# A change to a kernel

A Trainium2 kernel in Tile for eight cores. Each change is traced through the code before it is run; then its result is given, and at the end why.

## The reference

~~~python
import numpy as np
import jax
import jax.numpy as jnp
def _softmax(x, axis=-1):
    return jax.nn.softmax(x, axis=axis)
def _gelu(x):
    return jax.nn.gelu(x, approximate=True)
def _silu(x):
    return jax.nn.silu(x)
def _sigmoid(x):
    return jax.nn.sigmoid(x)
def _layernorm(x, axis=-1, eps=1e-05):
    m = jnp.mean(x, axis=axis, keepdims=True)
    v = jnp.var(x, axis=axis, keepdims=True)
    return (x - m) / jnp.sqrt(v + eps)
def _scatter_add(tgt, idx, src, axis=0):
    return tgt.at[idx].add(src)
def _segment_sum(src, seg, n):
    return jax.ops.segment_sum(src, seg, n)
kernel_name = 'mk_xattn_seq_d1_seqx_r2_2a8985'
def setup_float32(seed: int=0):
    np.random.seed(seed)
    _w = jnp.asarray
    def _rec_inputs():
        import jax
        import jax.numpy as jnp
        _rk = jax.random.key(0)
        x = -0.000125 + 0.9999 * jax.random.normal(jax.random.fold_in(_rk, 1), (8, 1024, 1024), jnp.float32)
        _lenS = 1024 - jax.random.randint(jax.random.fold_in(_rk, 7), (8,), 0, max(1, 1024 // 4) + 1, jnp.int32)
        _lenS2 = 64 - jax.random.randint(jax.random.fold_in(_rk, 8), (8,), 0, max(1, 64 // 4) + 1, jnp.int32)
        _ctx_1024P = jax.random.normal(jax.random.fold_in(_rk, 11), (8, 16, 512), jnp.float32)
        _ctx_1024c = jax.random.dirichlet(jax.random.fold_in(_rk, 511), 0.3 * jnp.ones((16,), jnp.float32), (8, 64))
        _ctx_1024t = jnp.einsum('bsk,bkd->bsd', _ctx_1024c, _ctx_1024P)
        _ctx_1024t = _ctx_1024t * jax.lax.rsqrt(jnp.mean(jnp.square(_ctx_1024t)) + 1e-12) * 0.953939
        ctx_1024 = 4.13588e-05 + 0.999923 * (_ctx_1024t + 0.3 * jax.random.normal(jax.random.fold_in(_rk, 611), (8, 64, 512), jnp.float32))
        return (x, ctx_1024)
    x, ctx_1024 = _rec_inputs()
    def _L0_xattn_setup():
        import jax, jax.numpy as jnp
        import numpy as np
        EPS = 1e-06
        def _rmsnorm(x, w):
            var = jnp.mean(jnp.square(x), axis=-1, keepdims=True)
            return x * jax.lax.rsqrt(var + EPS) * w
        key = jax.random.key(0)
        ks = jax.random.split(key, 6)
        B, N, M = (4, 2048, 1024)
        d_model, memory_dim = (1024, 512)
        hidden_states = jax.random.normal(ks[0], (B, N, d_model), dtype=jnp.float32)
        memory = jax.random.normal(ks[1], (B, M, memory_dim), dtype=jnp.float32)
        W_mem = jax.random.normal(ks[2], (d_model, memory_dim), dtype=jnp.float32) / np.sqrt(memory_dim)
        W_gate = jax.random.normal(ks[3], (d_model, 2 * d_model), dtype=jnp.float32) / np.sqrt(2 * d_model)
        b_gate = jax.random.normal(ks[4], (d_model,), dtype=jnp.float32) * 0.01
        norm_w = jnp.ones((d_model,), dtype=jnp.float32)
        return {'hidden_states': hidden_states, 'memory': memory, 'W_mem': W_mem, 'W_gate': W_gate, 'b_gate': b_gate, 'norm_w': norm_w}
    _L0_xattn_all = _L0_xattn_setup()
    _L0_xattn_in = {k: v for k, v in _L0_xattn_all.items() if k in ('W_mem', 'W_gate', 'b_gate', 'norm_w')}
    del _L0_xattn_all
    return {'x': x, 'ctx_1024': ctx_1024, 'L0_xattn_W_mem': _L0_xattn_in['W_mem'], 'L0_xattn_W_gate': _L0_xattn_in['W_gate'], 'L0_xattn_b_gate': _L0_xattn_in['b_gate'], 'L0_xattn_norm_w': _L0_xattn_in['norm_w']}
def reference_float32(x, ctx_1024, L0_xattn_W_mem, L0_xattn_W_gate, L0_xattn_b_gate, L0_xattn_norm_w):
    import jax
    import jax.numpy as jnp
    def _L0_xattn_ref(hidden_states, memory, W_mem, W_gate, b_gate, norm_w):
        import jax, jax.numpy as jnp
        import numpy as np
        EPS = 1e-06
        def _rmsnorm(x, w):
            var = jnp.mean(jnp.square(x), axis=-1, keepdims=True)
            return x * jax.lax.rsqrt(var + EPS) * w
        D = hidden_states.shape[-1]
        memory_proj = jnp.einsum('bme,de->bmd', memory, W_mem)
        scores = jnp.einsum('bnd,bmd->bnm', hidden_states, memory_proj) / jnp.sqrt(jnp.float32(D))
        attn = jax.nn.softmax(scores, axis=-1)
        memory_context = jnp.einsum('bnm,bmd->bnd', attn, memory_proj)
        gate_input = jnp.concatenate([hidden_states, memory_context], axis=-1)
        gate = jax.nn.sigmoid(jnp.einsum('bnf,df->bnd', gate_input, W_gate) + b_gate)
        fused = hidden_states + gate * memory_context
        return _rmsnorm(fused, norm_w)
    x = _L0_xattn_ref(x, ctx_1024, L0_xattn_W_mem, L0_xattn_W_gate, L0_xattn_b_gate, L0_xattn_norm_w)
    return x
def setup_inputs():
    return {k: jnp.asarray(v).astype(jnp.bfloat16) for k, v in setup_float32(0).items()}
def reference(**inputs):
    out = reference_float32(**{k: v.astype(jnp.float32) for k, v in inputs.items()})
    return jax.tree.map(lambda v: v.astype(jnp.bfloat16), out)
~~~

## The kernel

This version passes the check below.

~~~python
import concourse.bass as bass
from concourse import masks, mybir
from concourse.libnrt import get_dma_mask_from_physical, logical_to_physical_core_id
ALL = ("core_a", "core_b", "hbm")
BF = mybir.dt.bfloat16
F32 = mybir.dt.float32
I32 = mybir.dt.int32
ET = mybir.EngineType
AF = mybir.ActivationFunctionType
ALU = mybir.AluOpType
AX = mybir.AxisListType
EPS = 1e-6
CUT = 512
ORDER = (1, 2, 4, 5, 6, 3, 7)
GROUPS = (((1,), (2,), (4,), (5,), (6,), (3,), (7,)), ((1,), (2, 4), (5, 6), (3,), (7,)))
MW_ROWS = (slice(0, 64), slice(64, 128))
MP_ROWS = (slice(64, 128), slice(0, 64))
def input_shard_spec():
    return {
        "x": (ALL, None, None),
        "ctx_1024": ("core_a", None, None),
        "L0_xattn_W_mem": (("core_b", "hbm"), None),
        "L0_xattn_W_gate": ("hbm", None),
        "L0_xattn_b_gate": ("hbm",),
    }
def _peers(arm):
    base = arm.logical - arm.logical % 8
    found = []
    for q in range(8):
        phys = logical_to_physical_core_id(base + q, arm.node_id_4)
        found.append((q, phys, get_dma_mask_from_physical(arm.pa.phys, phys)))
    return found
def _split_masks(peers, n):
    return {q: ((1 << n) - 1) << (n * i) for i, (q, _, _) in enumerate(peers)}
def _single_masks(peers):
    taken = 0
    masks_of = {}
    for q, _, mask in sorted(peers, key=lambda p: bin(p[2]).count("1")):
        free = mask & ~taken
        masks_of[q] = free & -free
        taken |= masks_of[q]
    return [masks_of[q] for q, _, _ in peers]
def _halve(mask):
    bits = [1 << b for b in range(16) if mask >> b & 1]
    return sum(bits[::2]), sum(bits[1::2])
def kernel(tc, ins, outs):
    nc = tc.nc
    x, ctx = ins["x"], ins["ctx_1024"]
    w_mem, w_gate = ins["L0_xattn_W_mem"], ins["L0_xattn_W_gate"]
    b_gate, norm_w = ins["L0_xattn_b_gate"], ins["L0_xattn_norm_w"]
    out = outs[0]
    with (
        tc.sbuf_pool(name="keep", bufs=1) as keep,
        tc.sbuf_pool(name="work", bufs=2) as work,
        tc.psum_pool(name="psum", bufs=1) as psum,
    ):
        def tile(shape, name, dt=BF):
            return keep.tile(shape, dt, name=name)
        lands = [[tile([128, 1024], f"land{t}_{r}") for r in range(1, 8)] for t in range(8)]
        w1t = [tile([128, 4, 8, 128], f"w1t{g}") for g in range(2)]
        mp_own = tile([128, 2, 256], "mp_own")
        mp_far = tile([128, 6, 256], "mp_far")
        mwmp = tile([128, 1024], "mwmp")
        ident = tile([128, 128], "ident")
        warm = tile([128, 128], "warm")
        wms = tile([128, 2, 512], "wms")
        cx = tile([128, 2, 512], "cx")
        w2 = tile([128, 2, 1024], "w2")
        xs = [tile([128, 1024], f"x{t}") for t in range(2)]
        w1 = [keep.tile([128, 1024], BF, tag="ld", bufs=8, name=f"w1_{k}") for k in range(4)]
        bb = tile([128, 256], "bb")
        wb = tile([128, 1024], "wb")
        w2t = tile([128, 8, 256], "w2t")
        wms_t = tile([128, 4, 256], "wms_t")
        cx_t = tile([128, 4, 256], "cx_t")
        power_of = tile([128, 1], "power_of", F32)
        mp_o = tile([128, 8, 64], "mp_o")
        word = tile([128, 1], "word")
        said = tile([128, 1], "said")
        heard = [tile([128, 1], f"heard{k}") for k in range(3)]
        mp_p = tile([128, 4, 2, 64], "mp_p")
        p_mw = tile([64, 4, 256], "p_mw")
        def bank(tag, shape, dt, name):
            return psum.tile(shape, dt, tag=tag, bufs={"g": 4, "mc": 2}.get(tag, 1), name=name)
        with tc.manual_schedule(), tc.collective(
            replica_groups=[list(range(8))],
            shared_outs=[mp_far[:], mwmp[:], w1t[1][:]] + [h[:] for h in heard] + [l[:] for ls in lands for l in ls],
            sems=7 + len(GROUPS[0]) + 2 * len(GROUPS[1]),
        ) as cc:
            def exchange(width, n, dst, src, sem, alone=False):
                for arm in tc.SwitchCoreId([ET.Pool], n=128):
                    me = arm.logical % 8
                    first = me // width * width
                    peers = _peers(arm)[first:first + width]
                    if alone:
                        peers = [p for p in peers if p[0] != me]
                    own = _split_masks(peers, n)
                    cc.remote_dma_fused([
                        bass.RemoteDMATransfer(
                            dma_engine_mask=own[q],
                            src=src(q, me),
                            dst=bass.Dst(dst(me, q), rid=arm.pa.rid, pnc=phys % 8, write_sem=sem.sem),
                        )
                        for q, phys, _ in peers
                    ])
                cc.wait_inc(sem, n * (width - alone), acquire=[dst(0, 0) if width == 2 else dst(None, 0)])
            def share_w1(c):
                cols = slice(2 * c, 2 * c + 2)
                exchange(2, 16, lambda me, q: w1t[1][:, cols], lambda q, me: w1t[0][:, cols], cc.sems[2 + c], alone=True)
            def transposes(pt, src, n, base=0):
                for f in range(n):
                    nc.tensor.transpose(pt[:, f, :], src[:, (base + f) * 128:(base + f + 1) * 128], ident[:])
            nc.vector.memset(warm[:], 0.0)
            masks.make_identity(nc, ident[:])
            nc.gpsimd.memset(power_of[:], -0.5)
            cxr = ctx[:, :, :].rearrange("b m e -> (b m) e").rearrange("(j p) e -> p j e", p=128)
            wmr = w_mem[:, :].rearrange("(c p) e -> p c e", p=128)
            nc.sync.dma_start(out=cx[:, 0, :], in_=cxr[:, 0, :])
            nc.scalar.dma_start(out=cx[:, 1, :], in_=cxr[:, 1, :])
            nc.sync.dma_start(out=wms[:, 0, :], in_=wmr[:, 0, :])
            nc.scalar.dma_start(out=wms[:, 1, :], in_=wmr[:, 1, :])
            nc.scalar.dma_start(out=xs[0][:], in_=x[0, 0:128, :])
            def load_w1(k):
                nc.sync.dma_start(out=w1[k][:], in_=w_gate[k * 128:(k + 1) * 128, 0:1024])
            load_w1(0)
            load_w1(1)
            pid = nc.sync.partition_id()
            slot = nc.sync.snap(((pid >> 1) & 1) * 256)
            hi, lo = (pid >> 1) & 1, pid & 1
            near = [nc.sync.snap(1024 + a * 512 + b * 256) for a in (hi, 1 - hi) for b in (lo, 1 - lo)]
            for d, cols in enumerate(near):
                nc.sync.dma_start(out=w2[:, :, 256 * d:256 * d + 256], in_=w_gate[bass.ds(slot, 256), bass.ds(cols, 256)].rearrange("(c p) d -> p c d", p=128))
            pid = nc.vector.partition_id()
            col0 = nc.vector.snap((pid & 3) * 64)
            half0 = nc.vector.snap((pid & 1) * 512)
            half1 = nc.vector.snap(512 - (pid & 1) * 512)
            hi, lo = (pid >> 1) & 1, pid & 1
            chunks = [nc.vector.snap(a * 4 + b * 2) for a in (hi, 1 - hi) for b in (lo, 1 - lo)]
            block0 = nc.vector.snap((pid & 1) * 4)
            block1 = nc.vector.snap(4 - (pid & 1) * 4)
            pid = nc.scalar.partition_id()
            mine = nc.scalar.snap((pid & 1) * 512)
            other = nc.scalar.snap(512 - (pid & 1) * 512)
            def spin(n):
                pw = bank("sc", [128, 128], F32, "pw")
                for _ in range(n):
                    nc.tensor.matmul(pw[:], warm[:], warm[:], start=True, stop=True)
            spin(19)
            for c in range(2):
                pt = bank("g", [128, 4, 128], BF, "pt")
                transposes(pt, cx[:, c, :], 4)
                nc.vector.tensor_copy(cx_t[:, :, c * 128:(c + 1) * 128], pt[:])
            for c in range(2):
                pt = bank("mc", [128, 4, 128], BF, "pt")
                transposes(pt, wms[:, c, :], 4)
                nc.vector.tensor_scalar(wms_t[:, :, c * 128:(c + 1) * 128], pt[:], 0.5, None, ALU.mult)
            for c in range(2):
                pm = bank("g", [128, 256], F32, "pm")
                for e in range(4):
                    nc.tensor.matmul(pm[:], wms_t[:, e, c * 128:(c + 1) * 128], cx_t[:, e, :], start=(e == 0), stop=(e == 3))
                (nc.vector.tensor_copy, nc.scalar.copy)[c](mp_own[:, c, :], pm[:])
            def place_of(me, q):
                if me is None:
                    return mp_far[:]
                d = (me ^ q) & 3
                return mp_far[:, 2 * d - 2:2 * d, :]
            exchange(4, 4, place_of, lambda q, me: mp_own[:], cc.sems[0], alone=True)
            def turn_w1(k):
                pt = bank("mc" if k == 1 else "g", [128, 8, 128], BF, "pt")
                transposes(pt, w1[k], 8)
                (nc.vector.tensor_copy if k % 2 else nc.scalar.copy)(w1t[0][:, k, :, :], pt[:])
            turn_w1(0)
            nc.gpsimd.memset(bb[:, 0:1], 0.0)
            nc.sync.dma_start(out=bb[:], in_=b_gate[bass.ds(slot, 256)].partition_broadcast(128))
            for k in range(2, 4):
                nc.gpsimd.memset(w1[k][:, 0:1], 0.0)
                load_w1(k)
            def transpose_x(t):
                pt = bank("tr", [128, 8, 128], BF, "pt")
                transposes(pt, xs[t], 8)
                xt = work.tile([128, 8, 128], BF, name="xt")
                (nc.scalar.copy if t else nc.vector.tensor_copy)(xt[:], pt[:])
                return xt
            xt = transpose_x(0)
            turn_w1(1)
            share_w1(0)
            nc.gpsimd.memset(xs[1][:, 0:1], 0.0)
            nc.sync.dma_start(out=xs[1][:], in_=x[0, 128:256, :])
            def scores(xt):
                ps = bank("sc", [128, 64], F32, "ps")
                for f in range(8):
                    nc.tensor.matmul(ps[:], xt[:, f, :], mp_o[:, f, :], start=(f == 0), stop=(f == 7))
                return ps
            def peak(ps):
                nm = work.tile([128, 1], F32, name="nm")
                nc.vector.tensor_reduce(nm[:], ps[:], AX.X, ALU.max, negate=True)
                return nm
            def power(ps, nm):
                pe = work.tile([128, 64], F32, name="pe")
                sm = work.tile([128, 1], F32, name="sm")
                nc.scalar.activation(pe[:], ps[:], AF.Exp, bias=nm[:], accum_out=sm[:])
                return pe, sm
            def invert(sm):
                rs = work.tile([128, 1], F32, name="rs")
                nc.vector.reciprocal(rs[:], sm[:])
                return rs
            def share(pe, rs, first=False):
                at = work.tile([128, 2, 64], BF, name="at")
                twice = pe[:].unsqueeze(1).to_broadcast([128, 2, 64])
                if first:
                    nc.vector.tensor_scalar(at[:], twice, rs[:], None, ALU.mult)
                else:
                    nc.scalar.mul(at[:], twice, rs[:])
                return at
            def turn(at):
                pa = bank("sc", [128, 128], BF, "pa")
                nc.tensor.transpose(pa[:], at[:].rearrange("p a b -> p (a b)"), ident[:])
                return pa
            def settle(pa):
                att = work.tile([128, 128], BF, name="att")
                nc.vector.tensor_copy(att[:], pa[:])
                return att
            def gate(pg, xt, h, fs):
                for f in fs:
                    nc.tensor.matmul(pg[:], xt[:, f, :], w1t[h][:, :, f, :], start=(f == 0), stop=False)
            def contexts(pgs, att):
                pcs = []
                for h in range(2):
                    s = slice(512 * h, 512 * h + 512)
                    rows = MW_ROWS[h]
                    nc.tensor.matmul(pgs[h][:].rearrange("p a b -> p (a b)"), att[rows, :], mwmp[rows, s], start=False, stop=True)
                    pc = bank("mc", [128, 512], F32, "pc")
                    rows = MP_ROWS[h]
                    nc.tensor.matmul(pc[:], att[rows, :], mwmp[rows, s], start=True, stop=True)
                    pcs.append(pc)
                return pcs
            def fuse(t, pgs, pcs, ps):
                fu = work.tile([128, 1024], BF, name="fu")
                u = work.tile([128, 1024], BF, name="u")
                sq = work.tile([128, 1024], BF, name="sq", bufs=1)
                ssq = work.tile([128, 2], F32, name="ssq")
                fw = work.tile([128, 1024], BF, name="fw")
                v = work.tile([128, 1], F32, name="v")
                rstd = work.tile([128, 1], F32, name="rstd")
                ths, at = [], None
                for h in range(2):
                    th = work.tile([128, 512], BF, name="th")
                    nc.scalar.activation(th[:], pgs[h][:].rearrange("p a b -> p (a b)"), AF.Tanh, scale=0.5)
                    ths.append(th)
                for h in range(2):
                    nc.vector.scalar_tensor_tensor(u[:, 512 * h:512 * h + 512], ths[h][:], 1.0, pcs[h][:], ALU.add, ALU.mult)
                lo, hi = slice(0, CUT), slice(CUT, 1024)
                nc.vector.tensor_tensor(fu[:, 0:512], u[:, 0:512], xs[t][:, bass.ds(half0, 512)], ALU.add)
                nc.gpsimd.tensor_tensor(fw[:, 0:512], fu[:, 0:512], wb[:, 0:512], ALU.mult)
                nc.vector.tensor_tensor(fu[:, 512:1024], u[:, 512:1024], xs[t][:, bass.ds(half1, 512)], ALU.add)
                nc.scalar.activation(sq[:, lo], fu[:, lo], AF.Square, scale=1.0 / 32.0, accum_out=ssq[:, 0:1])
                if ps is not None:
                    pe, sm = power(ps, peak(ps))
                nc.vector.scalar_tensor_tensor(sq[:, hi], fu[:, hi], 1.0 / 1024.0, fu[:, hi], ALU.mult, ALU.mult, accum_out=ssq[:, 1:2])
                if ps is not None:
                    at = share(pe, invert(sm))
                nc.vector.tensor_scalar(v[:], ssq[:, 0:1], ssq[:, 1:2], EPS, ALU.add, ALU.add)
                nc.gpsimd.tensor_tensor(rstd[:], v[:], power_of[:], ALU.pow)
                nc.vector.tensor_tensor(fw[:, 512:1024], fu[:, 512:1024], wb[:, 512:1024], ALU.mult)
                return fw, rstd, at
            def group_of(t, q):
                return next(g for g in GROUPS[t > 0] if q in g)
            def sem_of(t, q):
                place = GROUPS[t > 0].index(group_of(t, q))
                t = t % 3
                return cc.sems[7 + sum(len(GROUPS[k > 0]) for k in range(t)) + place]
            def call(t):
                told = heard[t % 3]
                for arm in tc.SwitchCoreId([ET.Pool], n=128):
                    if arm.logical % 8 == 0:
                        peers = _peers(arm)
                        nc.gpsimd.memset(lands[t][6][:, 0:1], 0.0)
                        nc.gpsimd.tensor_copy(word[:], lands[t][6][:, 0:1])
                        cc.remote_dma_fused([
                            bass.RemoteDMATransfer(
                                dma_engine_mask=m, src=word[:],
                                dst=bass.Dst(told[:], rid=arm.pa.rid, pnc=phys % 8, write_sem=cc.sems[4 + t % 3].sem),
                            )
                            for (q, phys, _), m in zip(peers, _single_masks(peers))
                        ])
                cc.wait_inc(cc.sems[4 + t % 3], 1, acquire=[told[:]])
            def finish(t, fw, rstd):
                ot = work.tile([128, 1024], BF, name="ot", bufs=3)
                nc.vector.tensor_scalar(ot[:], fw[:], rstd[:], None, ALU.mult)
                rows = slice(t * 128, (t + 1) * 128)
                for arm in tc.SwitchCoreId([ET.Pool, ET.SP], n=128):
                    peers = _peers(arm)
                    me = arm.logical % 8
                    root = peers[0][1]
                    if me == 0:
                        nc.sync.dma_start(out=out[0, rows, :], in_=ot[:])
                        for q in ORDER:
                            group = group_of(t, q)
                            if q == group[0]:
                                n = sum(bin(get_dma_mask_from_physical(peers[p][1], root)).count("1") for p in group)
                                cc.wait_inc(sem_of(t, q), n, acquire=[lands[t][p - 1][:] for p in group])
                            nc.sync.dma_start(out=out[q, rows, :], in_=lands[t][q - 1][:])
                    else:
                        sem = sem_of(t, me)
                        if me % 2:
                            masks_of = _halve(peers[0][2])
                            cc.remote_dma_fused([
                                bass.RemoteDMATransfer(
                                    dma_engine_mask=masks_of[h],
                                    src=ot[:, 512 * h:512 * h + 512],
                                    dst=bass.Dst(lands[t][me - 1][:, 512 - 512 * h:1024 - 512 * h], rid=arm.pa.rid, pnc=root % 8, write_sem=sem.sem),
                                )
                                for h in range(2)
                            ])
                        else:
                            cc.remote_dma(
                                lands[t][me - 1][:], ot[:], remote_sem=sem,
                                pid=root % 8, routing_id=arm.pa.rid, dma_engine_mask=peers[0][2],
                            )
            def pair():
                return [bank("g", [128, 4, 128], F32, "pg") for _ in range(2)]
            def gate_part(pg, xt, h, i):
                for f in range(8):
                    nc.tensor.matmul(pg[:, 2 * i:2 * i + 2, :], xt[:, f, :], w1t[h][:, 2 * i:2 * i + 2, f, :], start=(f == 0 and i == 0), stop=False)
            def turn_w2(i):
                pt = bank("tr" if i else "g", [128, 4, 2, 128], BF, "pt")
                for f in range(4):
                    for c in range(2):
                        nc.tensor.transpose(pt[:, f, c, :], w2[:, c, (4 * i + f) * 128:(4 * i + f + 1) * 128], ident[:])
                (nc.scalar.copy, nc.vector.tensor_copy)[i](w2t[:, 4 * i:4 * i + 4, :], pt[:].rearrange("p f c n -> p f (c n)"))
            turn_w2(0)
            pgs = pair()
            for f in range(8):
                nc.tensor.matmul(pgs[0][:, 0, :], xt[:, f, :], w1t[0][:, 0, f, :], start=(f == 0), stop=False)
            turn_w2(1)
            for f in range(8):
                nc.tensor.matmul(pgs[0][:, 1, :], xt[:, f, :], w1t[0][:, 1, f, :], start=False, stop=False)
            for d, chunk in enumerate(chunks):
                src = mp_far[:, 2 * d - 2:2 * d, :] if d else mp_own[:]
                nc.vector.tensor_scalar(mp_o[:, bass.ds(chunk, 2), :], src[:, :, bass.ds(col0, 64)], 1.0 / 16.0, None, ALU.mult)
            for i, block in enumerate((block1, block0)):
                nc.vector.tensor_scalar(mp_p[:, :, i, :], mp_o[:, bass.ds(block, 4), :], 16.0, None, ALU.mult)
            def memory_part(pm, j, fs):
                for f in fs:
                    src = mp_far[:, f - 2, :] if f > 1 else mp_own[:, f, :]
                    nc.tensor.matmul(pm[:], src[:, j * 128:(j + 1) * 128], w2t[:, f, :], start=(f == 0), stop=(f == 7))
                if f == 7:
                    for i in range(2):
                        s = slice(64 * i, 64 * i + 64)
                        nc.vector.scalar_tensor_tensor(p_mw[:, 2 * j + i, :], pm[s, :], 2.0, bb[s, :], ALU.mult, ALU.add)
            def slot_of(me, q):
                if me is None:
                    return mwmp[:]
                h = (me ^ q) & 1
                o = 512 * h + (me >> 1 & 1) * 256
                return mwmp[MW_ROWS[h], o:o + 256]
            pms = [bank("mc", [128, 256], F32, "pm") for _ in range(2)]
            for j in range(2):
                memory_part(pms[j], j, range(2))
            memory_part(pms[0], 0, range(2, 8))
            turn_w1(2)
            turn_w1(3)
            share_w1(1)
            memory_part(pms[1], 1, range(2, 8))
            exchange(4, 4, slot_of, lambda q, me: p_mw[:, q % 4, :], cc.sems[1])
            nc.gpsimd.memset(wb[:, 0:1], 0.0)
            for t in range(2, 8):
                xs.append(keep.tile([128, 1024], BF, tag="ld", bufs=8, name=f"x{t}"))
                nc.gpsimd.memset(xs[t][:, 0:1], 0.0)
                nc.sync.dma_start(out=xs[t][:], in_=x[0, t * 128:(t + 1) * 128, :])
            gate_part(pgs[1], xt, 1, 0)
            ps = scores(xt)
            pe, sm = power(ps, peak(ps))
            nc.scalar.dma_start(out=wb[:, 0:512], in_=norm_w[bass.ds(mine, 512)].partition_broadcast(128))
            nc.scalar.dma_start(out=wb[:, 512:1024], in_=norm_w[bass.ds(other, 512)].partition_broadcast(128))
            at = share(pe, invert(sm), first=True)
            pt = bank("g", [128, 4, 128], BF, "pt")
            for f in range(4):
                nc.tensor.transpose(pt[:, f, :], mp_p[:, f, :, :].rearrange("p a b -> p (a b)"), ident[:])
            for h in range(2):
                rows, s = MP_ROWS[h], slice(512 * h, 512 * h + 512)
                nc.vector.tensor_copy(mwmp[rows, s], pt[rows].rearrange("p f c -> p (f c)"))
            gate_part(pgs[0], xt, 0, 1)
            att = settle(turn(at))
            nxt = transpose_x(1)
            gate_part(pgs[1], xt, 1, 1)
            pcs = contexts(pgs, att)
            for t in range(1, 8):
                xt = nxt
                ps = scores(xt)
                if t > 3:
                    nc.gpsimd.tensor_copy(said[:], heard[(t - 4) % 3][:])
                fw, rstd, at = fuse(t - 1, pgs, pcs, ps)
                pgs = pair()
                gate(pgs[0], xt, 0, range(8))
                if t < 7:
                    nxt = transpose_x(t + 1)
                n = 4 if t < 7 else 6
                gate(pgs[1], xt, 1, range(n))
                pa = turn(at)
                finish(t - 1, fw, rstd)
                if 2 <= t < 7:
                    call(t - 2)
                att = settle(pa)
                gate(pgs[1], xt, 1, range(n, 8))
                pcs = contexts(pgs, att)
            nc.gpsimd.tensor_copy(said[:], heard[4 % 3][:])
            fw, rstd, _ = fuse(7, pgs, pcs, None)
            finish(7, fw, rstd)
~~~

## The check

Each version is built for the chip and then run in the instruction-level simulator with its race detector on. The run must end, and the outputs must be finite and agree with the reference within bounds. A version can fail by a data race, a semaphore race, a deadlock, NaN or inf, wrong values, a read of memory that it has not written, or a refusal by the build. The simulator fills memory that was never written with NaN and refuses most reads of bytes that still belong to an earlier tile. Tile gives a tile its slot at its first write; tiles of one tag take their slots in the order in which the code first writes them, while other ready work may be reordered; a deadlock over slots is found when the kernel is built.

## Change 1, to the kernel above

~~~diff
--- before.py
+++ after.py
@@ -85,7 +85,7 @@
         with tc.manual_schedule(), tc.collective(
             replica_groups=[list(range(8))],
             shared_outs=[mp_far[:], mwmp[:], w1t[1][:]] + [h[:] for h in heard] + [l[:] for ls in lands for l in ls],
-            sems=7 + len(GROUPS[0]) + 2 * len(GROUPS[1]),
+            sems=8 + len(GROUPS[0]) + 2 * len(GROUPS[1]),
         ) as cc:
             def exchange(width, n, dst, src, sem, alone=False):
                 for arm in tc.SwitchCoreId([ET.Pool], n=128):
@@ -268,7 +268,7 @@
             def sem_of(t, q):
                 place = GROUPS[t > 0].index(group_of(t, q))
                 t = t % 3
-                return cc.sems[7 + sum(len(GROUPS[k > 0]) for k in range(t)) + place]
+                return cc.sems[8 + sum(len(GROUPS[k > 0]) for k in range(t)) + place]
             def call(t):
                 told = heard[t % 3]
                 for arm in tc.SwitchCoreId([ET.Pool], n=128):
@@ -284,6 +284,17 @@
                             for (q, phys, _), m in zip(peers, _single_masks(peers))
                         ])
                 cc.wait_inc(cc.sems[4 + t % 3], 1, acquire=[told[:]])
+            def lanes(peers, p, q):
+                return bin(get_dma_mask_from_physical(peers[p][1], peers[q][1])).count("1")
+            def pass_on():
+                for arm in tc.SwitchCoreId([ET.Pool], n=128):
+                    peers = _peers(arm)
+                    if arm.logical % 8 == 2:
+                        cc.wait_inc(cc.sems[7], lanes(peers, 7, 2), acquire=[lands[0][0][:]])
+                        cc.remote_dma(
+                            lands[0][6][:], lands[0][0][:], remote_sem=sem_of(0, 7),
+                            pid=peers[0][1] % 8, routing_id=arm.pa.rid, dma_engine_mask=peers[0][2],
+                        )
             def finish(t, fw, rstd):
                 ot = work.tile([128, 1024], BF, name="ot", bufs=3)
                 nc.vector.tensor_scalar(ot[:], fw[:], rstd[:], None, ALU.mult)
@@ -297,9 +308,14 @@
                         for q in ORDER:
                             group = group_of(t, q)
                             if q == group[0]:
-                                n = sum(bin(get_dma_mask_from_physical(peers[p][1], root)).count("1") for p in group)
+                                n = sum(lanes(peers, 2 if t == 0 and p == 7 else p, 0) for p in group)
                                 cc.wait_inc(sem_of(t, q), n, acquire=[lands[t][p - 1][:] for p in group])
                             nc.sync.dma_start(out=out[q, rows, :], in_=lands[t][q - 1][:])
+                    elif t == 0 and me == 7:
+                        cc.remote_dma(
+                            lands[0][0][:], ot[:], remote_sem=cc.sems[7],
+                            pid=peers[2][1] % 8, routing_id=arm.pa.rid, dma_engine_mask=peers[2][2],
+                        )
                     else:
                         sem = sem_of(t, me)
                         if me % 2:
@@ -399,6 +415,8 @@
                 gate(pgs[1], xt, 1, range(n))
                 pa = turn(at)
                 finish(t - 1, fw, rstd)
+                if t == 1:
+                    pass_on()
                 if 2 <= t < 7:
                     call(t - 2)
                 att = settle(pa)
~~~

### Trace

1. The diff, hunk by hunk.
 - `sems=7 + ...` becomes `8 + ...`: the size of `cc.sems`.
 - `sem_of` has base 8 instead of 7: semaphore indices for the lands.
 - New `lanes(peers, p, q)`: popcount of the mask from p to q. New `pass_on()`: core 2 waits on `cc.sems[7]`, then sends `lands[0][0]` to `lands[0][6]` on core 0.
 - In `finish`, core 0's count uses `lanes(peers, 2 if t == 0 and p == 7 else p, 0)`.
 - In `finish`, a new arm for t=0 and me=7: one whole `remote_dma` of `ot[:]` into `lands[0][0]` on core 2, semaphore `cc.sems[7]`.
 - In the loop, `pass_on()` is called after `finish(0, ...)`, at t=1.

2. Semaphore indices. `GROUPS[0]` has 7 groups and `GROUPS[1]` has 5, so there are 8+7+10 = 25 semaphores, indices 0 to 24. With t%3 = 0 the base is 8; at t=0 places 0..6 give 8..14, and at t=3 and 6 places 0..4 give 8..12. With t%3 = 1 the base is 8+7 = 15, indices 15..19; with t%3 = 2 it is 20, indices 20..24. The highest, 24, fits. Exchanges use 0, 1, 2 and 3; `call` uses 4, 5 and 6. Index 7 is therefore free for the relay, and only one sender and one waiter use it.

3. First hop count. Core 7 sends with `dma_engine_mask=peers[2][2]`, where `_peers(arm)` on core 7 forms `get_dma_mask_from_physical(arm.pa.phys, phys)`, that is 7 to 2. Core 2 waits `lanes(peers, 7, 2)`, the popcount of the same pair. The tuple's second entry is phys, so `peers[7][1]` and `peers[2][1]` are physical ids in either arm. The increments and the wait agree.

4. Second hop count. Core 2 sends to `pid=peers[0][1] % 8` with `peers[0][2]`, mask 2 to 0, on `sem_of(0, 7)` = `cc.sems[14]`. Core 0, for p=7 and t=0, waits `lanes(peers, 2, 0)`. These agree. For the other p the count is `lanes(peers, p, 0)`, which equals the replaced expression because `root = peers[0][1]`. At t=0 every group is a single core, so no other increment reaches index 14 at t=0. Core 2's own block goes on place 1, index 9. No mixing is found.

5. Could index 14 be met again later? At t=3 and t=6 the group list has 5 entries, so indices stop at 12. Indices 8..12 are reused at t=3, and the gate is `call(0)` with `told`, sent by core 0 after `nc.gpsimd.memset(lands[t][6][:, 0:1], 0.0)`. That memset must follow the output DMA that read `lands[0][6]`, which in program order is the last in `ORDER`. Core 0's SP-issued DMAs follow waits on all places, core 7's relay included. The gate still covers the round.

6. Deadlock? Core 7's send at t=1 follows its `fuse(0)` and needs only exchanges 0 to 3. Core 2 issues its own send for t=0 first, in `finish(0)`, then blocks in `pass_on`. Every exchange was issued before that, in the code ahead of the loop, so core 7 does not need anything core 2 issues after `pass_on`. Core 0 waits for core 2's forward, which needs core 7 only. `call(0)` comes after `pass_on` on every core. There is no cycle.

7. Memory on core 2. Is `lands[0][0]` on core 2 touched by anybody else? Core 1 writes `lands[0][0]`, but with `pid=root`/`pnc=root % 8`, so on core 0. The read of it by `nc.sync.dma_start(out=out[q, rows, :], in_=lands[t][q - 1][:])` stands in the `me == 0` arm. On core 2 the only writer is core 7, and the forward comes after `acquire=[lands[0][0][:]]` with the full count. The tile is in `shared_outs`. No unwritten read: the whole [128, 1024] is written by core 7. The DMA skill page says that the full completion increment means the data has landed; the wait takes all lanes.

8. On core 0, `lands[0][6]` is written from another core only by core 2's forward now, because the new `elif t == 0 and me == 7` takes core 7 out of the `else`. No double write.

9. `ot` on core 7 has `bufs=3`, slot reused at `finish(3)`. Local reuse must wait for the remote DMA's reading of `ot`, as it does for other sends. The `call(0)` gate comes from core 0 after the relayed block has arrived, which also places the first hop's reading before t=3 work that follows `said`. It closes.

10. Operands: `cc.remote_dma` of a [128, 1024] BF tile into a tile of the same shape is the same form as the even cores' send. No shape or engine fault.

11. Now the contents. The removed path for core 7 was the `me % 2` branch: `src=ot[:, 512 * h:512 * h + 512]` to `lands[t][me - 1][:, 512 - 512 * h:1024 - 512 * h]`. For h=0 this moves columns 0:512 to 512:1024, and for h=1 columns 512:1024 to 0:512. It exchanges the halves. Is the exchange needed for core 7?

12. On core 7, `half0 = (pid & 1) * 512` = 512 and `half1` = 0. `fu[:, 0:512]` adds `xs[t][:, bass.ds(half0, 512)]`, i.e. x columns 512:1024; `fu[:, 512:1024]` adds x columns 0:512. `wb[:, 0:512]` loads `norm_w[bass.ds(mine, 512)]` with `mine` = 512. The weights agree: `w1t[0]` is the core's own shard of `w_gate`, sharded over "hbm", and `w1t[1]` the partner's. So in `ot` on an odd core, columns 0:512 are model columns 512:1024, and the reverse. The exchange was required.

13. Does either new hop exchange the halves? Hop one: `cc.remote_dma(lands[0][0][:], ot[:], ...)`, column for column. Hop two: `cc.remote_dma(lands[0][6][:], lands[0][0][:], ...)`, column for column again. Core 0 then does `nc.sync.dma_start(out=out[7, 0:128, :], in_=lands[0][6][:])`, also column for column. Nothing restores the order.

14. Size of the effect: `out[7, 0:128, :]` gets its two 512-column halves swapped. That is 128·1024 of 8·1024·1024 elements, one in 64. The values are unit-scale after the RMS norm and the two halves are unrelated, so each wrong element differs by about 1.4 on average in RMS; the relative error over the whole output is about sqrt(2/64) ≈ 0.18, and over the batch row far more. All are finite.

15. Weighing: counts, indices, ordering and the wait graph of the relay all close. The swapped halves occur on every schedule and raise no earlier error, since every byte is written and waited for. The remaining doubt is whether the tool accepts an acquire of a shared tile on core 2; the printed lines show the same form elsewhere. The forecast is finite wrong values in the first 128 rows of batch 7.

Verdict before the run: it gives wrong values (chance of passing: 3 in 100).

### Result

The version gave wrong values.

~~~text
AssertionError: relative error 1.772458e-01 > 2e-2
assert 0.17724584798292792 < 0.02
~~~

## Trying a fix

Steps 11 to 14 hold: core 7 lost its half exchange on the way to `out[7, 0:128, :]`, and sqrt(2/64), about 0.177, matches the reported 0.17724584798292792. Restoring the order in core 0's store needs no mask to be split and leaves every count unchanged.

~~~diff
--- before.py
+++ after.py
@@ -311,5 +311,9 @@
                                 n = sum(lanes(peers, 2 if t == 0 and p == 7 else p, 0) for p in group)
                                 cc.wait_inc(sem_of(t, q), n, acquire=[lands[t][p - 1][:] for p in group])
-                            nc.sync.dma_start(out=out[q, rows, :], in_=lands[t][q - 1][:])
+                            if t == 0 and q == 7:
+                                for h in (1, 0):
+                                    nc.sync.dma_start(out=out[q, rows, 512 - 512 * h:1024 - 512 * h], in_=lands[t][q - 1][:, 512 * h:512 * h + 512])
+                            else:
+                                nc.sync.dma_start(out=out[q, rows, :], in_=lands[t][q - 1][:])
                     elif t == 0 and me == 7:
                         cc.remote_dma(
~~~

The two stores cover all 1024 columns and put each half in its model place. Both follow the wait on `sem_of(0, 7)`. The read of columns 0:512 is issued last, so the one-column memset in `call(0)` still follows it; the other half is never rewritten. No semaphore count or space total moves. The remaining risk is an ordering fault, which looks small. Chance of passing: 90 in 100.

The patched version passed the check.

The pass confirms the swapped halves as the cause and shows no further fault behind them; the patched version was not run on a chip. The patch cures the fault and keeps the relay with its counts and semaphores. It gives up the single store of this block: core 0 now issues two SP stores of 512 columns. The exchange could also stand in either hop, as a fused pair of half sends; no run tested that.

## Why change 1 failed

The rule comes from the code: each block must reach `out` in model column order, and the `ot` of an odd core holds its two halves in exchanged order. A route may restore that order at any one place, but only once.

Before the change, the `me % 2` branch with its two half transfers protected this block.

A chip would also store the swapped halves, since the copies are in the program itself (not run).

The trace in hindsight. The forecast was right, by the real cause. Steps 11 to 13 decided it, and step 14 sized it.

Step 6's "then blocks in `pass_on`" fits the forward, not `cc.wait_inc`, which, as called here without `block_collective=True`, executes nothing and holds no engine. Core 2's later accesses of `lands[0][0]`, here the forward's read, wait for the count. The conclusion that no cycle exists stands.

The recounted semaphores (25, indices 0 to 24) and lane counts hold. The failing run reached the comparison, so it settles step 15's doubt about the acquire on core 2: the build accepted it. The patched version passed with the relay, its counts and its acquire unchanged.

To carry over. When a transfer is rerouted through another core, check whether the old send also permuted the data, as the half exchange on odd cores did here, and find which place on the new route, a hop or the final store, does that permutation.
